# A change to a kernel

A Trainium2 kernel in Tile. Each change is traced through the code before it is run; then its result is given, and at the end why.

## The inputs

The reference program's inputs, by name, type and shape:

~~~text
L0_attn_inputs: float32 [8, 512, 128]
L0_attn_wq0: float32 [128, 128]
L0_attn_wq1: float32 [128, 128]
L0_attn_wk0: float32 [128, 128]
L0_attn_wk1: float32 [128, 128]
L0_attn_wv: float32 [128, 128]
L0_attn_wo: float32 [128, 128]
L0_attn_l0: float32 [8]
L0_attn_l1: float32 [8]
L0_attn_l2: float32 [8]
L0_attn_l3: float32 [8]
L0_attn_ln_w: float32 [16, 8]
L0_attn_ln_b: float32 [16, 8]
L0_ffn_gate_w: float32 [128, 4]
L0_ffn_gate_b: float32 [4]
L0_ffn_sw1: float32 [2, 128, 512]
L0_ffn_sb1: float32 [2, 512]
L0_ffn_sw2: float32 [2, 512, 128]
L0_ffn_sb2: float32 [2, 128]
L0_ffn_rw1: float32 [4, 128, 512]
L0_ffn_rb1: float32 [4, 512]
L0_ffn_rw2: float32 [4, 512, 128]
L0_ffn_rb2: float32 [4, 128]
L1_attn_Wq: float32 [128, 128]
L1_attn_bq: float32 [128]
L1_attn_Wk: float32 [128, 128]
L1_attn_bk: float32 [128]
L1_attn_Wv: float32 [128, 128]
L1_attn_bv: float32 [128]
L1_attn_Wo: float32 [128, 128]
L1_attn_bo: float32 [128]
L1_ffn_router_w: float32 [64, 128]
L1_ffn_correction_bias: float32 [64]
L1_ffn_up_w: float32 [64, 128, 64]
L1_ffn_down_w: float32 [64, 64, 128]
L1_ffn_shared_up_w: float32 [128, 256]
L1_ffn_shared_down_w: float32 [256, 128]
L2_attn_ln_w: float32 [128]
L2_attn_ln_b: float32 [128]
L2_attn_Wq: float32 [128, 128]
L2_attn_Wk: float32 [128, 128]
L2_attn_Wv: float32 [128, 256]
L2_attn_conv_q: float32 [128, 4]
L2_attn_conv_k: float32 [128, 4]
L2_attn_conv_v: float32 [256, 4]
L2_attn_Wb: float32 [128, 4]
L2_attn_Wa: float32 [128, 4]
L2_attn_A_log: float32 [4]
L2_attn_dt_bias: float32 [4]
L2_attn_Wg: float32 [128, 256]
L2_attn_norm_w: float32 [64]
L2_attn_Wo: float32 [256, 128]
L2_ffn_gate_w: float32 [128, 8]
L2_ffn_gate_b: float32 [8]
L2_ffn_w1: float32 [8, 128, 512]
L2_ffn_b1: float32 [8, 512]
L2_ffn_w2: float32 [8, 512, 128]
L2_ffn_b2: float32 [8, 128]
L3_attn_Wq: float32 [128, 1024]
L3_attn_Wk: float32 [128, 1024]
L3_attn_Wv: float32 [128, 1024]
L3_attn_Wo: float32 [1024, 128]
L3_attn_bo: float32 [128]
L3_attn_rel_pos_bias: float32 [16, 128]
L3_ffn_w_gate: int32 [384, 128]
L3_ffn_w_up: int32 [384, 128]
L3_ffn_w_down: int32 [128, 384]
~~~

## The kernel

This version passes the check below. Parts that the changes do not touch are left out, as marked.

~~~python
from contextlib import ExitStack
import concourse.bass as bass
import concourse.tile as tile
from concourse import mybir
from concourse.masks import make_identity
from concourse._compat import with_exitstack
F32 = mybir.dt.float32
I32 = mybir.dt.int32
AF = mybir.ActivationFunctionType
ALU = mybir.AluOpType
AX = mybir.AxisListType
B, S, D = 8, 512, 128
P = 128
NT = S // P
H8 = 16
NEG = -3.0e38
def bcast(ap, axis, n):
    ap = ap.unsqueeze(axis)
    shape = list(ap.shape)
    shape[axis] = n
    return ap.to_broadcast(shape)
@with_exitstack
def tile_kernel(ctx: ExitStack, tc: tile.TileContext, w: dict, out: bass.AP):
    nc = tc.nc
    V, G, A, T = nc.vector, nc.gpsimd, nc.scalar, nc.tensor
    const = ctx.enter_context(tc.tile_pool(name="const", bufs=1))
    xpool = ctx.enter_context(tc.tile_pool(name="xpool", bufs=1))
    wk = None
    sm = ctx.enter_context(tc.tile_pool(name="sm", bufs=4))
# ... lines 30 to 43 stand in the diff
        nc.sync.dma_start(x, w["L0_attn_inputs"][b].rearrange("(t p) d -> p t d", p=P))
        xs.append(x)
    ident = const.tile([P, P], F32, name="ident")
    make_identity(nc, ident)
# ... lines 48 to 51 left out
    G.affine_select(out=lower, in_=lower, compare_op=ALU.is_gt, fill=0.0, base=0,
                    pattern=[[1, 8], [-1, 8]], channel_multiplier=0)
    blk = const.tile([P, 4], F32, name="blk")
    G.memset(blk, 1.0)
    G.affine_select(out=blk, in_=blk, compare_op=ALU.is_ge, fill=0.0, base=0, pattern=[[-32, 4]], channel_multiplier=1)
    G.affine_select(out=blk, in_=blk, compare_op=ALU.is_ge, fill=0.0, base=31, pattern=[[32, 4]], channel_multiplier=-1)
    n_evac = [0]
    def evac(dst, src):
        n_evac[0] += 1
        if n_evac[0] % 2:
            A.copy(dst, src)
        else:
            V.tensor_copy(dst, src)
    def mm(out_, lhsT, rhs, start=True, stop=True):
        T.matmul(out_, lhsT, rhs, start=start, stop=stop)
    def row_bcast(pool, src, n, name):
        t = pool.tile([P, n], F32, name=name)
        nc.sync.dma_start(t, src.partition_broadcast(P))
        return t
    def rsqrt(dst, src, scale, eps):
# ... lines 72 to 74 left out
        V.tensor_scalar(x, src, scale, eps, ALU.mult, ALU.add)
        V.tensor_scalar(dst.bitcast(I32), x.bitcast(I32), 1, None, ALU.logical_shift_right)
        V.tensor_scalar(dst.bitcast(I32), dst.bitcast(I32), -1, 0x5F3759DF, ALU.mult, ALU.add)
        for _ in range(3):
# ... lines 79 to 81 left out
    def layernorm(src, name, tag="xn", bufs=None):
        st = sm.tile([P, NT, 6], F32, tag="lnst", name=f"st{name}")
        mv = sm.tile([P, NT, 2], F32, tag="lnmv", name=f"mv{name}")
        rs = sm.tile([P, NT], F32, tag="lnrs", name=f"rs{name}")
        for t in range(NT):
            V.bn_stats(st[:, t, :], src[:, t, :])
            V.bn_aggr(mv[:, t, :], st[:, t, :])
        rsqrt(rs, mv[:, :, 1], 1.0, 1e-5)
        xn = wk.tile([P, NT, D], F32, tag=tag, name=f"{tag}{name}", bufs=bufs)
        for t in range(NT):
# ... lines 92 to 98 stand in the diff
        evac(dst, pt)
        return dst
    def top(k, wts, E, name, first=None):
        gt = sm.tile([P, NT, E, E], F32, tag="rk1", name=f"gt{name}", bufs=2)
        eq = sm.tile([P, NT, E, E], F32, tag="rk2", name=f"eq{name}", bufs=2)
# ... lines 104 to 108 left out
        rank = sm.tile([P, NT, E], F32, tag="rank", name=f"rank{name}", bufs=2)
        V.tensor_reduce(rank, gt, AX.X, ALU.add)
        if first is not None:
            V.tensor_scalar(first, rank, 0.5, None, ALU.is_lt)
# ... lines 113 to 119 stand in the diff
        V.tensor_tensor(lg, pl[:, 0 : NT * E].rearrange("p (t e) -> p t e", e=E), bcast(gb, 1, NT), ALU.add)
        m = sm.tile([P, NT], F32, tag="lgm", name=f"lgm{name}", bufs=2)
        V.tensor_reduce(m, lg, AX.X, ALU.max)
        V.tensor_tensor(lg, lg, bcast(m, 2, E), ALU.subtract)
        A.activation(lg, lg, AF.Exp)
        V.tensor_reduce(m, lg, AX.X, ALU.add)
        V.reciprocal(m, m)
# ... lines 127 to 157 stand in the diff
        t = pool.tile([P, H8, 32], F32, name=name)
        G.memset(t, 0.0)
        G.tensor_copy(t[:, :, 0:8], raw.rearrange("p (h k) -> p h k", k=8))
        return t
    def columns(pool, parts, n, name):
        raw = wk.tile([P, D], F32, tag="raw", name=f"raw{name}")
        at = 0
# ... lines 165 to 171 stand in the diff
        return dst
    def loaded(pool, shape, src, name, tag=None):
# ... lines 174 to 198 stand in the diff
            t = fw.tile([P, 2, S], F32, tag="fw", name=f"{name}{e}")
            nc.sync.dma_start(t[:, 0, :], w1[e])
            nc.sync.dma_start(t[:, 1, :].rearrange("p (c o) -> p c o", o=D), w2[e].rearrange("(c p) o -> p c o", p=P))
            tiles.append(t)
        return tiles
    def layer0():
# ... lines 205 to 211 stand in the diff
            for n in ("wq0", "wk0", "wq1", "wk1", "wv", "wo"):
                c[n] = loaded(lp, [P, D], w[f"L0_attn_{n}"], f"l0{n}")
            c["gw"] = loaded(lp, [P, 4], w["L0_ffn_gate_w"], "l0gw")
            c["gb"] = row_bcast(lp, w["L0_ffn_gate_b"], 4, "l0gb")
            c["lnw"] = row_bcast(lp, w["L0_attn_ln_w"].rearrange("h k -> (h k)"), D, "l0lnw")
            c["lnb"] = row_bcast(lp, w["L0_attn_ln_b"].rearrange("h k -> (h k)"), D, "l0lnb")
# ... lines 218 to 223 left out
            A.activation(ld, ld, AF.Exp)
# ... lines 225 to 237 left out
            av = psA.tile([P, S], F32, tag="A", name="av0", bufs=1)
# ... lines 239 to 250 left out
            def step(gen, n=1):
                for _ in range(n):
                    next(gen, None)
# ... lines 254 to 257 left out
            with tc.manual_schedule(engines={mybir.EngineType.PE}):
# ... lines 259 to 265 left out
                ffn = ffn0(c)
# ... lines 267 to 270 left out
                for b in range(B):
# ... lines 272 to 287 left out
                    drain(greatest, values, gate, done)
                    done = finish0(b, c)
                drain(ffn, done)
    def score_rows(lp, dram):
        KA, QA = ([[[lp.tile([P, S], F32, name=f"l0{n}A{i}{m}{g}") for g in range(4)] for m in range(2)] for i in range(2)]
                  for n in "kq")
        row = lp.tile([1, H8], F32, name="l0slr")
# ... lines 295 to 333 left out
        at = 0
# ... lines 335 to 343 left out
        xn = layernorm(xs[b], f"0_{b}", bufs=1)
        yield
        xnT = transposed(xn, "xnT", f"xnT0_{b}", bufs=3)
# ... lines 347 to 350 left out
                pp = psS.tile([P, S], F32, tag="S", name=f"p{n}0_{b}_{m}")
# ... lines 352 to 361 left out
        pv = psS.tile([P, S], F32, tag="S", name=f"pv0_{b}")
# ... lines 363 to 375 left out
    def attention0_greatest(b, c):
        KA, QA = c["KA"][b % 2], c["QA"][b % 2]
        mx = {}
        def to_row(i):
            g, m = divmod(i, 2)
            pt = psS.tile([P, S], F32, tag="S", name=f"pmx{b}_{i}")
# ... lines 382 to 388 left out
            mx[i] = sm.tile([P, NT, 4], F32, tag="mx", name=f"mx0_{b}_{i}")
            for qb in range(NT):
                N = (qb + 1) * P
                pss = [psS.tile([P, S], F32, tag="S", name=f"ps0_{b}_{i}_{qb}_{j}") for j in range(4)]
# ... lines 393 to 404 left out
        KA, QA, VT, av = c["KA"][b % 2], c["QA"][b % 2], c["VT"][b % 3], c["av"]
# ... lines 406 to 419 left out
            pt = psS.tile([P, S], F32, tag="S", name=f"pth0_{b}_{i}")
# ... lines 421 to 437 left out
                Pt = [wk.tile([P, 2, S], F32, tag="PT", name=f"PT0_{b}_{i}_{kb}_{k}", bufs=4) for k in range(2)]
                pss = [psS.tile([P, S], F32, tag="S", name=f"pt0_{b}_{i}_{kb}_{j}") for j in range(4)]
# ... lines 440 to 479 left out
        aT = transposed(H2, "hsq", f"aT0_{b}", bufs=1)
        yield
        s_ps = psS.tile([P, S], F32, tag="S", name=f"s0_{b}")
        for t in range(NT):
            mm(s_ps[:, t * P : (t + 1) * P], aT[:, t * P : (t + 1) * P], c["wo"])
        s_sb = wk.tile([P, NT, D], F32, tag="s_sb", name=f"s0sb_{b}", bufs=1)
# ... lines 486 to 489 left out
        pt = psS.tile([P, S], F32, tag="S", name=f"pg0_{b}")
# ... lines 491 to 509 left out
    def ffn0(c):
        N = 24
        C, hs, pos = {}, {}, {}
# ... lines 513 to 515 left out
        def up(b, u):
# ... lines 517 to 521 left out
            ph = psS.tile([P, S], F32, tag="S", name=f"ph0_{b}_{u}")
# ... lines 523 to 528 left out
        def down(b, u):
            e, f = divmod(u, 4)
            if u == 0:
                pos[b] = psA.tile([P, S], F32, tag="O", name=f"po0_{b}", bufs=1)
                mm(pos[b], c["b2"], c["wT"][b], start=True, stop=False)
            mm(pos[b], c["ex"][e][:, 1, f * P : (f + 1) * P], hs.pop((b, u)), start=False, stop=u == N - 1)
            if u == N - 1:
                th = wk.tile([P, S], F32, tag="th", name=f"th0_{b}")
                A.activation(th, pos[b], AF.Tanh, scale=0.5)
                V.scalar_tensor_tensor(th, th, 1.0, pos[b], ALU.add, ALU.mult)
                c["po"][b] = th
        units = [(b, u) for b in range(B) for u in range(N)]
        lag = 2
        for i in range(len(units) + lag):
            if i < len(units):
                up(*units[i])
            if i >= lag:
                down(*units[i - lag])
            yield
    def layer1():
# ... lines 549 to 555 stand in the diff
            for n in "qkvo":
                c["w" + n] = loaded(lp, [P, D], w[f"L1_attn_W{n}"], f"l1w{n}")
            c["bo"], c["bv"] = (row_bcast(lp, w[f"L1_attn_b{n}"], D, f"l1b{n}") for n in "ov")
# ... lines 559 to 563 left out
            for i in range(8):
# ... lines 565 to 569 left out
                ex.append(t)
            c["ex"] = ex
            c["su"] = loaded(lp, [P, 2 * P], w["L1_ffn_shared_up_w"], "l1su")
# ... lines 573 to 588 left out
            av = psA.tile([P, S], F32, tag="A", name="av1", bufs=1)
# ... lines 590 to 593 left out
            def step(gen, n=1):
                for _ in range(n):
                    next(gen, None)
            shared["bias"] = position_rows(lp)
            with tc.manual_schedule(engines={mybir.EngineType.PE}):
# ... lines 599 to 606 left out
                ffn = ffn1(c)
                for _ in attention1_greatest(0, c):
                    step(ffn, 2)
                for b in range(B):
                    values = attention1_values(b, c)
                    greatest = attention1_greatest(b + 1, c) if b + 1 < B else selected(c)
                    inputs, routed = (attention1_inputs(b + 2, c), route(b + 2, c)) if b + 2 < B else (iter(()), iter(()))
# ... lines 614 to 631 left out
        xn = layernorm(xs[b], f"1_{b}", bufs=1)
        yield
        xnT = transposed(xn, "xnT", f"xnT1_{b}", bufs=3)
# ... lines 635 to 639 left out
            pp = psS.tile([P, S], F32, tag="S", name=f"p{n}1_{b}")
# ... lines 641 to 649 left out
        pv = psS.tile([P, S], F32, tag="S", name=f"pv1_{b}")
# ... lines 651 to 657 left out
        pm = psS.tile([P, S], F32, tag="S", name=f"pm{b}")
        for t in range(NT):
            mm(pm[:, H8 * t : H8 * (t + 1)], flat["q"][:, t * P : (t + 1) * P], ks[:, 0:H8])
        at = H8 * b
# ... lines 662 to 670 left out
    def attention1_greatest(b, c):
        KA, QA = c["KA"][b % 2], c["QA"][b % 2]
        nm = {}
# ... lines 674 to 677 left out
            pt = psS.tile([P, S], F32, tag="S", name=f"pnm{b}_{g}")
# ... lines 679 to 684 left out
        for g in range(4):
            nm[g] = wk.tile([P, 4, NT], F32, tag="nm", name=f"nm{b}_{g}")
            for qb in range(NT):
                pss = [psS.tile([P, S], F32, tag="S", name=f"ps1_{b}_{g}_{qb}_{j}") for j in range(4)]
                for j in range(4):
                    rows = slice(32 * j, 32 * j + 32)
# ... lines 691 to 697 left out
    def attention1_values(b, c):
        KA, QA, VT, av = c["KA"][b % 2], c["QA"][b % 2], c["VT"][b % 3], c["av"]
        Hh = c["lp"].tile([P, NT, H8, 8], F32, name=f"H1_{b}")
# ... lines 701 to 710 left out
            pt = psS.tile([P, S], F32, tag="S", name=f"pth1_{b}_{g}")
# ... lines 712 to 717 left out
        for g in range(4):
            for kb in range(NT):
                Pt = [wk.tile([P, 2, S], F32, tag="PT", name=f"PT1_{b}_{g}_{kb}_{i}", bufs=4) for i in range(2)]
                pss = [psS.tile([P, S], F32, tag="S", name=f"pt1_{b}_{g}_{kb}_{j}") for j in range(4)]
                for j in range(4):
                    rows = slice(32 * j, 32 * j + 32)
# ... lines 724 to 730 left out
        while later:
            for f in [later.pop(0) for _ in range(len(later))]:
                f()
    def selected(c):
        lp = c["lp"]
# ... lines 736 to 738 left out
        for at in range(0, n, 8):
            V.max(m8, work)
            if n - at < 8:
                V.memset(m8[:, n - at :], NEG)
            V.match_replace(work, m8, work, NEG)
# ... lines 744 to 750 stand in the diff
        c["M"] = M
    def outputs1(c):
        aTs = {}
        def first(b):
            Hm = wk.tile([P, NT, H8, 8], F32, tag="h", name=f"Hm{b}", bufs=4)
            G.tensor_tensor(Hm, c["H"][b], bcast(c["M"][:, :, H8 * b : H8 * (b + 1)], 3, 8), ALU.mult)
            aTs[b] = transposed(Hm.rearrange("p t h k -> p t (h k)"), "aT", f"aT1_{b}")
        def second(b):
            s_ps = psS.tile([P, S], F32, tag="S", name=f"s1_{b}")
            for t in range(NT):
                mm(s_ps[:, t * P : (t + 1) * P], aTs[b][:, t * P : (t + 1) * P], c["wo"])
            gt = wk.tile([P, NT, D], F32, tag="gt", name=f"gl1_{b}")
            nc.sync.dma_start(gt, c["gs"][b])
            s_sb = wk.tile([P, NT, D], F32, tag="h", name=f"s1sb_{b}", bufs=4)
            V.tensor_tensor(s_sb, s_ps.rearrange("p (t d) -> p t d", d=D), bcast(c["bo"], 1, NT), ALU.add)
            V.tensor_tensor(s_sb, s_sb, gt, ALU.mult)
            G.tensor_tensor(xs[b], xs[b], s_sb, ALU.add)
        for b in range(B + 1):
            if b < B:
                first(b)
            if b:
                second(b - 1)
# ... lines 773 to 779 stand in the diff
        A.activation(sc, pl[:, 0 : NT * 64].rearrange("p (t e) -> p t e", e=64), AF.Tanh, scale=0.5)
        V.tensor_scalar(sc, sc, 0.5, 0.5, ALU.mult, ALU.add)
# ... lines 782 to 785 left out
        m1 = sm.tile([P, NT * 8], F32, tag="m1", name=f"m1{nm}", bufs=2)
        m2 = sm.tile([P, NT * 8], F32, tag="m2", name=f"m2{nm}", bufs=2)
        cnt = sm.tile([P, NT * 8], F32, tag="cnt", name=f"cnt{nm}", bufs=2)
# ... lines 789 to 822 left out
    def ffn1(c):
        N = 34
        C, hs, pos = {}, {}, {}
# ... lines 826 to 836 left out
        def up(b, u):
            if u % 2 == 0:
                weights(b, u + 2)
            ph = psS.tile([P, S], F32, tag="S", name=f"ph1_{b}_{u}")
            mm(ph, next(iter(maps(b, u))), c["xnT"][b])
# ... lines 842 to 847 left out
        def down(b, u):
            if u == 0:
                pos[b] = psA.tile([P, S], F32, tag="O", name=f"po1_{b}", bufs=1)
            mm(pos[b], tuple(maps(b, u))[1], hs.pop((b, u)), start=u == 0, stop=u == N - 1)
            if u == N - 1:
                th = wk.tile([P, S], F32, tag="th", name=f"th1_{b}", bufs=1)
# ... lines 854 to 856 left out
        def gate(b, th):
            pt = psS.tile([P, S], F32, tag="S", name=f"pg1_{b}")
# ... lines 859 to 864 left out
            c["gs"].append(gd)
        units = [(b, u) for b in range(B) for u in range(N)]
        lag = 2
        for i in range(len(units) + lag):
            if i < len(units):
                up(*units[i])
            if i >= lag:
                b, u = units[i - lag]
                th = down(b, u)
                if u == N - 1:
                    ended = (b, th)
                if u == 2 and b or i == len(units) + lag - 1:
                    gate(*ended)
            yield
    CAP = int(1.25 * B * S / 8)
    def layer2():
# ... lines 881 to 887 stand in the diff
            c = dict(lp=lp, dram=dram, units={})
            c["xn_d"] = dram.tile([B * S, D], F32, name="l2xn_d")
# ... lines 890 to 893 left out
            c["gw"] = loaded(lp, [P, 8], w["L2_ffn_gate_w"], "l2gw")
            c["gb"] = row_bcast(lp, w["L2_ffn_gate_b"], 8, "l2gb")
            def step(gen, n=1):
                for _ in range(n):
                    next(gen, None)
            def drain(*gens):
                for gen in gens:
                    for _ in gen:
                        pass
            with tc.manual_schedule(engines={mybir.EngineType.PE}):
# ... lines 904 to 907 left out
                with tc.tile_pool(name="route2", bufs=1) as rp:
# ... lines 909 to 916 left out
                with tc.tile_pool(name="ex2", bufs=1) as ep:
# ... lines 918 to 920 left out
                    N = 2 * NT
# ... lines 922 to 941 left out
        lp = c["lp"]
# ... lines 943 to 978 left out
        lp = c["lp"]
        wc = lp.tile([P, 4, S], F32, name="l2wc")
        for i, (n, k) in enumerate((("k", 0), ("q", 0), ("v", 0), ("v", 1))):
            raw = wk.tile([P, D], F32, tag="th", name=f"l2raw{i}", bufs=2)
# ... lines 983 to 985 left out
            pt = psS.tile([P, S], F32, tag="S", name=f"ptw{i}")
# ... lines 987 to 990 left out
            pt = psS.tile([P, S], F32, tag="S", name=f"ptv{i}")
# ... lines 992 to 999 left out
        wo = loaded(lp, [P, 2, D], w["L2_attn_Wo"].rearrange("(c p) o -> p c o", p=P), "l2wo")
# ... lines 1001 to 1014 left out
        lp = c["lp"]
        c["rs2"] = lp.tile([P, B, NT], F32, name="rs2")
        c["lg"] = lp.tile([P, B * NT, 8], F32, name="l2lg")
        pl = psA.tile([P, S], F32, tag="A", name="pl2", bufs=1)
# ... lines 1019 to 1040 left out
                pt = psS.tile([P, S], F32, tag="S", name=f"pxn2_{b}")
                for t in range(NT):
                    T.transpose(pt[:, t * P : (t + 1) * P], xn[:, t, :], ident)
                xnT = wk.tile([P, S], F32, tag="th", name=f"xnT2_{b}", bufs=2)
# ... lines 1045 to 1051 left out
        N = B * NT
# ... lines 1053 to 1055 left out
        G.iota(iota, pattern=[[1, n40]], base=0, channel_multiplier=0, allow_small_or_imprecise_dtypes=True)
        base = tile_("base", 8)
        G.iota(base, pattern=[[CAP, 8]], base=-8 * CAP - 1, channel_multiplier=0, allow_small_or_imprecise_dtypes=True)
        token = tile_("token", N)
        G.iota(token, pattern=[[P, N]], base=0, channel_multiplier=1, allow_small_or_imprecise_dtypes=True)
# ... lines 1061 to 1088 left out
        pt = psS.tile([P, S], F32, tag="S", name="prk2")
# ... lines 1090 to 1103 left out
        keep, row = b_, a
# ... lines 1105 to 1108 left out
        c["row"] = c["lp"].tile([P, 2, N], I32, name="l2row")
        c["wt"] = c["lp"].tile([P, 2, N], F32, name="l2wt2")
# ... lines 1111 to 1116 left out
            V.tensor_scalar(c["row"][:, i, :], m, 8.0 * CAP + 0.25, None, ALU.add)
            V.tensor_tensor(tmp, wts, first, ALU.mult)
            V.tensor_reduce(c["wt"][:, i, :], tmp, AX.X, ALU.add)
# ... lines 1120 to 1129 left out
        pr = psA.tile([P, S], F32, tag="O", name="pr2", bufs=1)
# ... lines 1131 to 1156 left out
        lp = c["lp"]
# ... lines 1158 to 1174 left out
            pt = [psS.tile([P, S], F32, tag="S", name=f"pxin{e}_{i}") for i in range(2)]
# ... lines 1176 to 1187 left out
                    ph = psS.tile([P, S], F32, tag="S", name=f"ph2_{e}_{f}_{i}")
# ... lines 1189 to 1197 left out
                pe = psS.tile([P, S], F32, tag="S", name=f"pe2_{e}_{first}")
# ... lines 1199 to 1240 left out
        nm = f"2_{u}"
# ... lines 1242 to 1250 left out
        pt = psS.tile([P, S], F32, tag="S", name=f"pnT{nm}")
# ... lines 1252 to 1263 left out
        rows = lambda ch, back: nb[back][:, ch, :]
        pb = psS.tile([P, S], F32, tag="S", name=f"pba{nm}")
# ... lines 1266 to 1271 left out
            pp = psS.tile([P, S], F32, tag="S", name=f"py{nm}_{ch}")
            for back in range(4):
                mm(pp, rows(ch, back), c["wc"][:, 3 - back, :], start=back == 0, stop=back == 3)
            th = wk.tile([P, S], F32, tag="th", name=f"thy{nm}_{ch}", bufs=2)
# ... lines 1276 to 1317 left out
        nm = f"2_{u}"
# ... lines 1319 to 1323 left out
            pp = psS.tile([P, 4, 4, 32], F32, tag="S", name=f"p{n}{nm}")
# ... lines 1325 to 1339 left out
        for _ in range(3):
# ... lines 1341 to 1350 left out
            pp = psS.tile([P, 16, 32], F32, tag="S", name=f"pY{nm}_{n}")
# ... lines 1352 to 1357 left out
            pp = psS.tile([P, 16, 32], F32, tag="S", name=f"pU{nm}_{n}")
# ... lines 1359 to 1374 left out
        A.activation(y, y, AF.Exp, scale=-1.0)
# ... lines 1376 to 1392 left out
        pt = psS.tile([P, S], F32, tag="S", name=f"pgw{u}")
# ... lines 1394 to 1401 left out
        pd = psS.tile([P, S], F32, tag="S", name=f"pd{u}")
# ... lines 1403 to 1407 left out
    def delta_scan(u, c):
# ... lines 1409 to 1413 left out
        for ch in range(4):
            nm = f"2_{u}_{ch}"
            st, Vb = c["st"], r["Vb"][:, ch]
            pk = psA.tile([P, 4, 64], F32, tag="A", name=f"pk{nm}", bufs=1)
# ... lines 1418 to 1439 left out
            po = psS.tile([P, 4, 64], F32, tag="S", name=f"po{nm}")
# ... lines 1441 to 1445 left out
    def delta_output(u, c):
# ... lines 1447 to 1456 left out
        xn = wk.tile([P, 4, D], F32, tag="xnU", name=f"xnr{nm}", bufs=2)
# ... lines 1458 to 1462 left out
        for k in range(2):
            pg = psS.tile([P, S], F32, tag="S", name=f"pg{nm}_{k}")
            mm(pg, c["g"][:, k * P : (k + 1) * P], r["n0"].rearrange("p c i -> p (c i)"))
            th = wk.tile([P, S], F32, tag="th", name=f"thg{nm}_{k}", bufs=2)
# ... lines 1467 to 1471 left out
            for ch in range(4):
                T.transpose(pt[:, ch].rearrange("p s i -> p (s i)"), o[:, ch, 2 * k : 2 * k + 2, :].rearrange("p h k -> p (h k)"), ident)
            x = wk.tile([P, 4, 4, 32], F32, tag="oT", name=f"oT{nm}_{k}", bufs=2)
            V.tensor_tensor(x.rearrange("p s c i -> p c s i"), pt, gg, ALU.mult)
            oT.append(x)
            yield
        s_ps = psS.tile([P, S], F32, tag="S", name=f"s{nm}")
        for s in range(4):
            for k in range(2):
                mm(s_ps[:, s * P : (s + 1) * P], oT[k][:, s].rearrange("p c i -> p (c i)"), c["o"][:, k, :], start=k == 0, stop=k == 1)
        s_sb = wk.tile([P, 4, D], F32, tag="s", name=f"s_sb{nm}", bufs=2)
        V.tensor_tensor(s_sb, s_ps.rearrange("p (s d) -> p s d", d=D), xn, ALU.add)
        nc.sync.dma_start(c["s_d"][u], s_sb.rearrange("p s d -> p (s d)"))
        r["s"] = True
        yield
    def layer3():
# ... lines 1488 to 1506 stand in the diff
        raw = pool.tile([H8, P], F32, name="l3rel")
        nc.sync.dma_start(raw, w["L3_attn_rel_pos_bias"])
        V.memset(row, NEG)
        V.tensor_scalar(row[:, S - P : S], raw, 1.0 / 64.0, None, ALU.mult)
        V.tensor_copy(row[:, 0 : S - P], row[:, S - P : S - P + 1].to_broadcast([H8, S - P]))
        flat = keep.tile([H8, P * n], F32, name="l3flat")
        nc.sync.dma_start(flat.rearrange("h (p n) -> h p n", n=n), bcast(row, 1, P))
        return flat
    def position_bias(pool, flat):
        n = S + P
        bias = pool.tile([P, H8, S], F32, name="l3bias")
        skewed = flat[:, 0 : P * (n - 1)].rearrange("h (p n) -> p h n", n=n - 1)
        nc.sync.dma_start(bias, skewed[:, :, P - 1 : P - 1 + S])
        return bias
    def dequantised(pool, src, name):
        raw = pool.tile([P, 3, P], I32, tag="rawi", name=f"rawi{name}")
        if src.shape[0] == P:
            nc.sync.dma_start(raw, src.rearrange("o (c p) -> o c p", p=P))
        else:
            nc.sync.dma_start(raw, src.rearrange("(c p) d -> p c d", p=P))
# ... lines 1527 to 1617 stand in the diff
    import concourse.bacc as _bacc
    import concourse.tile as _tile
# ... lines 1620 to 1623 left out
    for name, a in inputs.items():
# ... lines 1625 to 1632 left out
~~~

## The check

Each version is built for the chip and then run in the instruction-level simulator with its race detector on. The run must end, and the outputs must be finite and agree with the reference within bounds. A version can fail by a data race, a semaphore race, a deadlock, NaN or inf, wrong values, a read of memory that it has not written, or a refusal by the build. The simulator fills memory that was never written with NaN and refuses most reads of bytes that still belong to an earlier tile. Tile gives a tile its slot at its first write; tiles of one tag take their slots in the order in which the code first writes them, while other ready work may be reordered; a deadlock over slots is found when the kernel is built. The race detector takes semaphore waits and drains, with what follows from them, as order. Queue order serves between TensorE's matmuls and transposes, except in the row-tile case below; on another engine it does not order a compute instruction's write after an earlier compute instruction's read, whatever the distance. It also counts as data races, when nothing orders them, two engines on one PSUM bank and 32-partition quadrant, reads included; two matmuls from different row tiles of one tiling mode into one bank and quadrant; and two Pool instructions in which different Q7 cores both read or both write the same 16 partitions, the cores being counted from each operand's start partition. A wait on an engine's compute instruction covers its earlier compute instructions. Most reads of SBUF or PSUM bytes last written under another tensor's name are refused, padding included.

## Change 1, to the kernel above

~~~diff
--- before.py
+++ after.py
@@ -30,14 +30,8 @@
     fw = None
     keep = ctx.enter_context(tc.tile_pool(name="keep", bufs=1, space=bass.MemoryType.DRAM))
     shared = {}
-    psS = psT = psA = None
-    Ttag = "T"
-    def psum_pools(lx, n, shared=False):
-        nonlocal psS, psT, psA, Ttag
-        pool = lambda k, bufs: lx.enter_context(tc.tile_pool(name=f"ps{k}{n}", bufs=bufs, space=bass.MemoryType.PSUM))
-        psS = pool("S", 6 if shared else 4)
-        psT, Ttag = (psS, "S") if shared else (pool("T", 2), "T")
-        psA = pool("A", 2)
+    psS = ctx.enter_context(tc.tile_pool(name="psS", bufs=6, space=bass.MemoryType.PSUM))
+    psA = ctx.enter_context(tc.tile_pool(name="psA", bufs=1, space=bass.MemoryType.PSUM))
     xs = []
     for b in range(B):
         x = xpool.tile([P, NT, D], F32, tag=f"x{b}", name=f"x{b}")
@@ -92,7 +86,7 @@
             V.tensor_scalar(xn[:, t, :], src[:, t, :], mv[:, t, 0:1], rs[:, t : t + 1], ALU.subtract, ALU.mult)
         return xn
     def transposed(src, tag, name, pool=None, bufs=None):
-        pt = psT.tile([P, S], F32, tag=Ttag, name=f"pt{name}")
+        pt = psS.tile([P, S], F32, tag="S", name=f"pt{name}")
         for t in range(NT):
             T.transpose(pt[:, t * P : (t + 1) * P], src[:, t, :], ident)
         dst = (pool or wk).tile([P, S], F32, tag=tag, name=name, bufs=bufs)
@@ -113,7 +107,7 @@
         V.tensor_scalar(rank, rank, k - 0.5, None, ALU.is_lt)
         return rank
     def softmax_gate(xnT, gw, gb, E, name):
-        pl = psT.tile([P, S], F32, tag=Ttag, name=f"pl{name}")
+        pl = psS.tile([P, S], F32, tag="S", name=f"pl{name}")
         for t in range(NT):
             mm(pl[:, t * E : (t + 1) * E], xnT[:, t * P : (t + 1) * P], gw)
         lg = sm.tile([P, NT, E], F32, tag="lg", name=f"lg{name}", bufs=2)
@@ -127,31 +121,12 @@
         V.tensor_tensor(lg, lg, bcast(m, 2, E), ALU.mult)
         return lg
     def weights_T(wts, E, name):
-        pt = psT.tile([P, S], F32, tag=Ttag, name=f"pw{name}")
+        pt = psS.tile([P, S], F32, tag="S", name=f"pw{name}")
         for t in range(NT):
             T.transpose(pt[0:E, t * P : (t + 1) * P], wts[:, t, :], ident)
         wT = wk.tile([64, S], F32, tag="wT", name=f"wT{name}")
         evac(wT[0:E, :], pt[0:E, :])
         return wT[0:E, :]
-    def gated(b, po, s_ps, name, s_bias=None, s_add=None):
-        s_sb = s_add
-        if s_add is None:
-            s_sb = wk.tile([P, NT, D], F32, tag="s_sb", name=f"s{name}")
-        s3 = s_ps.rearrange("p (t d) -> p t d", d=D)
-        if s_bias is not None:
-            V.tensor_tensor(s_sb, s3, bcast(s_bias, 1, NT), ALU.add)
-        elif s_add is not None:
-            V.tensor_tensor(s_sb, s3, s_add, ALU.add)
-        else:
-            evac(s_sb, s3)
-        th = wk.tile([P, S], F32, tag="th", name=f"th{name}")
-        A.activation(th, po, AF.Tanh, scale=0.5)
-        V.scalar_tensor_tensor(th, th, 1.0, po, ALU.add, ALU.mult)
-        pt = psT.tile([P, S], F32, tag=Ttag, name=f"pg{name}")
-        for t in range(NT):
-            T.transpose(pt[:, t * P : (t + 1) * P], th[:, t * P : (t + 1) * P], ident)
-        V.scalar_tensor_tensor(s_sb, pt.rearrange("p (t d) -> p t d", d=D), 0.5, s_sb, ALU.mult, ALU.mult)
-        G.tensor_tensor(xs[b], xs[b], s_sb, ALU.add)
     def padded(pool, src, name):
         raw = wk.tile([P, D], F32, tag="raw", name=f"raw{name}")
         nc.sync.dma_start(raw, src)
@@ -165,7 +140,7 @@
         for src, k in parts:
             nc.sync.dma_start(raw[at : at + k, :], src)
             at += k
-        pt = psT.tile([P, S], F32, tag=Ttag, name=f"ptc{name}")
+        pt = psS.tile([P, S], F32, tag="S", name=f"ptc{name}")
         T.transpose(pt[:, 0:n], raw[0:n, :], ident[0:n, 0:n])
         dst = pool.tile([P, n], F32, name=name)
         evac(dst, pt[:, 0:n])
@@ -174,25 +149,6 @@
         t = pool.tile(shape, F32, name=name, tag=tag or name)
         nc.sync.dma_start(t, src)
         return t
-    def values(xnT, wv, name, bias=None):
-        v = wk.tile([P, NT, S], F32, tag="v", name=f"v{name}", bufs=1)
-        for t in range(NT):
-            pv = psS.tile([P, S], F32, tag="S", name=f"pv{name}_{t}")
-            mm(pv, xnT[:, t * P : (t + 1) * P], wv.rearrange("p h k -> p (h k)"))
-            if bias is None:
-                evac(v[:, t, :], pv)
-            else:
-                V.tensor_tensor(v[:, t, :], pv, bias, ALU.add)
-        return v
-    def weighted_values(pool, av, Pt, v, col, width, row, qb, nk, name):
-        pt = psT.tile([P, S], F32, tag=Ttag, name=f"ptp{name}")
-        for kb in range(nk):
-            T.transpose(pt[:, kb * P : (kb + 1) * P], Pt[:, kb * P : (kb + 1) * P], ident)
-        PT = pool.tile([P, S], F32, tag="PT", name=f"PT{name}", bufs=4)
-        evac(PT[:, : nk * P], pt[:, : nk * P])
-        for kb in range(nk):
-            mm(av[row : row + width, qb * P : (qb + 1) * P], v[:, kb, col : col + width],
-               PT[:, kb * P : (kb + 1) * P], start=kb == 0, stop=kb == nk - 1)
     def ffn_weights(w1, w2, n, name):
         tiles = []
         for e in range(n):
@@ -205,7 +161,6 @@
         nonlocal wk
         with ExitStack() as lx:
             lp = lx.enter_context(tc.tile_pool(name="l0", bufs=1))
-            psum_pools(lx, 0, shared=True)
             wk = lx.enter_context(tc.tile_pool(name="wk0", bufs=2))
             dram = lx.enter_context(tc.tile_pool(name="dram0", bufs=2, space=bass.MemoryType.DRAM))
             c = dict(lp=lp, dram=dram)
@@ -549,7 +504,6 @@
         nonlocal wk
         with ExitStack() as lx:
             lp = lx.enter_context(tc.tile_pool(name="l1", bufs=1))
-            psum_pools(lx, 1, shared=True)
             wk = lx.enter_context(tc.tile_pool(name="wk1", bufs=2))
             dram = lx.enter_context(tc.tile_pool(name="dram1", bufs=2, space=bass.MemoryType.DRAM))
             c = dict(lp=lp, dram=dram)
@@ -744,7 +698,7 @@
             yield
         V.tensor_scalar(work, work, NEG, None, ALU.is_equal)
         M = lp.tile([P, NT, P], F32, name="M")
-        pt = psT.tile([P, S], F32, tag=Ttag, name="ptM")
+        pt = psS.tile([P, S], F32, tag="S", name="ptM")
         for t in range(NT):
             T.transpose(pt[:, t * P : (t + 1) * P], work[:, t * P : (t + 1) * P], ident)
         evac(M, pt.rearrange("p (t c) -> p t c", c=P))
@@ -773,7 +727,7 @@
     def route(b, c):
         nm = f"1_{b}"
         xnT, cb = c["xnT"][b], c["cb"]
-        pl = psT.tile([P, S], F32, tag=Ttag, name=f"pl{nm}")
+        pl = psS.tile([P, S], F32, tag="S", name=f"pl{nm}")
         for t in range(NT):
             mm(pl[:, t * 64 : (t + 1) * 64], xnT[:, t * P : (t + 1) * P], c["rw"])
         sc = wk.tile([P, NT, 64], F32, tag="sc", name=f"sc{nm}", bufs=1)
@@ -881,7 +835,6 @@
         nonlocal wk, fw
         with ExitStack() as lx:
             lp = lx.enter_context(tc.tile_pool(name="l2", bufs=1))
-            psum_pools(lx, 2, shared=True)
             fw = lx.enter_context(tc.tile_pool(name="fw2", bufs=3))
             wk = lx.enter_context(tc.tile_pool(name="wk2", bufs=1))
             dram = lx.enter_context(tc.tile_pool(name="dram2", bufs=1, space=bass.MemoryType.DRAM))
@@ -1488,19 +1441,161 @@
         nonlocal wk
         with ExitStack() as lx:
             lp = lx.enter_context(tc.tile_pool(name="l3", bufs=1))
-            psum_pools(lx, 3)
             wk = lx.enter_context(tc.tile_pool(name="wk3", bufs=2))
-            wq, wkk, wv = (loaded(lp, [P, 1024], w[f"L3_attn_W{n}"], f"l3w{n}") for n in "qkv")
-            wo = loaded(lp, [P, 8, D], w["L3_attn_Wo"].rearrange("(g p) o -> p g o", p=P), "l3wo")
-            bias = position_bias(lp, shared["bias"])
-            bo = row_bcast(lp, w["L3_attn_bo"], D, "l3bo")
-            gT, uT, dT = (dequantised(lp, w[f"L3_ffn_w_{n}"], n) for n in ("gate", "up", "down"))
-            for b in range(B):
-                xn = layernorm(xs[b], f"3_{b}")
-                xnT = transposed(xn, "xnT", f"xnT3_{b}")
-                s_ps = attention3(b, xnT, lp, wq, wkk, wv, wo, bias)
-                po = ffn3(b, xnT, gT, uT, dT)
-                gated(b, po, s_ps, f"3_{b}", s_bias=bo)
+            c = dict(lp=lp, xnT={}, v={}, qk={}, P={}, PT={}, th={}, s={})
+            for n in "vqk":
+                c["w" + n] = loaded(lp, [P, 1024], w[f"L3_attn_W{n}"], f"l3w{n}")
+            c["bias"] = position_bias(lp, shared["bias"])
+            c["wo"] = loaded(lp, [P, 8, D], w["L3_attn_Wo"].rearrange("(g p) o -> p g o", p=P), "l3wo")
+            G.tensor_scalar(c["wq"], c["wq"], 1.0 / 64.0, 0.0, ALU.mult, ALU.add)
+            bo = lp.tile([1, NT, D], F32, name="l3bo")
+            for t in range(NT):
+                nc.sync.dma_start(bo[:, t, :], w["L3_attn_bo"].rearrange("(o d) -> o d", o=1))
+            c["bo"] = bo.rearrange("o t d -> o (t d)")
+            one = lp.tile([1, P], F32, name="l3one")
+            G.memset(one, 1.0)
+            c["one"] = one
+            c["gT"], c["uT"], c["dT"] = (dequantised(lp, w[f"L3_ffn_w_{n}"], n) for n in ("gate", "up", "down"))
+            def step(gen, n=1):
+                for _ in range(n):
+                    next(gen, None)
+            groups = [(b, g) for b in range(B) for g in range(8)]
+            stages = ((5, transposed3), (6, summed3))
+            with tc.manual_schedule(engines={mybir.EngineType.PE}):
+                inputs = inputs3(0, c)
+                for _ in inputs:
+                    pass
+                for n in "qk":
+                    project3(n, *groups[0], c)
+                ffn, done = iter(()), iter(())
+                for r in range(4 * len(groups) + 9):
+                    i, new = r % 4, r // 4
+                    if new < len(groups):
+                        b, g = groups[new]
+                        if g == 0 and i == 0:
+                            inputs = inputs3(b + 1, c) if b + 1 < B else iter(())
+                            ffn = ffn3(b, c)
+                        scores3(b, g, i, c)
+                    for lag, stage in stages:
+                        if 0 <= r - lag < 4 * len(groups):
+                            stage(*groups[(r - lag) // 4], (r - lag) % 4, c)
+                    at = r - 12
+                    if at >= 0 and at % 4 == 0 and at // 4 < len(groups):
+                        projected3(*groups[at // 4], c)
+                        if groups[at // 4][1] == 7:
+                            done = finish3(groups[at // 4][0], c)
+                    if i < 2 and new + 1 < len(groups):
+                        project3("qk"[i], *groups[new + 1], c)
+                    elif i == 2:
+                        step(ffn)
+                    else:
+                        step(inputs, 2)
+                    step(done)
+                for gen in (ffn, done):
+                    for _ in gen:
+                        pass
+    def inputs3(b, c):
+        xn = layernorm(xs[b], f"3_{b}", bufs=1)
+        yield
+        yield
+        c["xnT"][b] = transposed(xn, "xnT", f"xnT3_{b}")
+        yield
+        v = c["v"][b] = wk.tile([P, NT, 1024], F32, tag="v3", name=f"v3_{b}")
+        for t in range(NT):
+            for i in range(2):
+                pv = psS.tile([P, S], F32, tag="S", name=f"pv3_{b}_{t}_{i}")
+                mm(pv, c["xnT"][b][:, t * P : (t + 1) * P], c["wv"][:, i * S : (i + 1) * S])
+                evac(v[:, t, i * S : (i + 1) * S], pv)
+                yield
+    def project3(n, b, g, c):
+        pp = psS.tile([P, S], F32, tag="S", name=f"p{n}3_{b}_{g}")
+        mm(pp, c["w" + n][:, g * P : (g + 1) * P], c["xnT"][b])
+        t = c["qk"][n, b, g] = wk.tile([P, S], F32, tag=f"{n}T", name=f"{n}T3_{b}_{g}")
+        evac(t, pp)
+    def scores3(b, g, qb, c):
+        N = (qb + 1) * P
+        nm = f"3_{b}_{g}_{qb}"
+        if qb == 0:
+            for j in range(2):
+                c["P"][b, g, j] = wk.tile([P, 10 * P], F32, tag="P", name=f"P3_{b}_{g}_{j}", bufs=6)
+        at = qb * (qb + 1) // 2 * P
+        Ps = [c["P"][b, g, j][:, at : at + N] for j in range(2)]
+        mx = sm.tile([P, 2], F32, tag="mx", name=f"mx{nm}")
+        l = sm.tile([P, 2], F32, tag="l", name=f"l{nm}")
+        qT, kT = (c["qk"][n, b, g] for n in "qk")
+        pss = [psS.tile([P, S], F32, tag="S", name=f"ps{nm}_{j}") for j in range(2)]
+        for j in range(2):
+            rows = slice(64 * j, 64 * j + 64)
+            mm(pss[j][:, :N], qT[rows, qb * P : (qb + 1) * P], kT[rows, :N])
+        for j in range(2):
+            V.tensor_tensor_reduce(Ps[j], pss[j][:, :N], c["bias"][:, 2 * g + j, (3 - qb) * P :], 1.0, NEG,
+                                   ALU.add, ALU.max, mx[:, j : j + 1])
+        V.tensor_scalar(mx, mx, -1.0, None, ALU.mult)
+        for j in range(2):
+            A.activation(Ps[j], Ps[j], AF.Exp, bias=mx[:, j : j + 1], accum_out=l[:, j : j + 1])
+        V.reciprocal(l, l)
+        for j in range(2):
+            G.tensor_scalar(Ps[j], Ps[j], l[:, j : j + 1], 1.0, ALU.mult, ALU.mult)
+    def transposed3(b, g, kb, c):
+        for j in range(2):
+            Pt = c["P"][b, g, j]
+            pt = psS.tile([P, S], F32, tag="S", name=f"ptp3_{b}_{g}_{kb}_{j}")
+            for qb in range(kb, NT):
+                at = (qb * (qb + 1) // 2 + kb) * P
+                T.transpose(pt[:, qb * P : (qb + 1) * P], Pt[:, at : at + P], ident)
+            x = c["PT"][b, g, j, kb] = wk.tile([P, S], F32, tag="PT", name=f"PT3_{b}_{g}_{kb}_{j}", bufs=4)
+            evac(x[:, kb * P :], pt[:, kb * P :])
+    def summed3(b, g, kb, c):
+        if kb == 0:
+            c["av"] = psA.tile([P, S], F32, tag="A", name=f"av3_{b}_{g}", bufs=1)
+        for j in range(2):
+            at = slice(kb * P, S)
+            h = 2 * g + j
+            mm(c["av"][64 * j : 64 * j + 64, at], c["v"][b][:, kb, 64 * h : 64 * h + 64], c["PT"][b, g, j, kb][:, at],
+               start=kb == 0, stop=kb == NT - 1)
+        if kb == NT - 1:
+            x = c["aT"] = wk.tile([P, S], F32, tag="aT", name=f"aT3_{b}_{g}")
+            evac(x, c["av"])
+    def projected3(b, g, c):
+        if g == 0:
+            c["s"][b] = psA.tile([P, S], F32, tag="O", name=f"s3_{b}", bufs=1)
+            mm(c["s"][b], c["one"], c["bo"], stop=False)
+        for t in range(NT):
+            mm(c["s"][b][:, t * P : (t + 1) * P], c["aT"][:, t * P : (t + 1) * P], c["wo"][:, g, :],
+               start=False, stop=g == 7 and t == NT - 1)
+        if g == 7:
+            s_sb = c["s"][b, "sb"] = wk.tile([P, NT, D], F32, tag="s_sb", name=f"s3sb_{b}")
+            A.copy(s_sb, c["s"][b].rearrange("p (t d) -> p t d", d=D))
+    def ffn3(b, c):
+        xnT = c["xnT"][b]
+        hs = []
+        for k in range(3):
+            pg = psS.tile([P, S], F32, tag="S", name=f"pg3_{b}_{k}")
+            mm(pg, c["gT"][:, k, :], xnT)
+            pu = psS.tile([P, S], F32, tag="S", name=f"pu3_{b}_{k}")
+            mm(pu, c["uT"][:, k, :], xnT)
+            h = wk.tile([P, S], F32, tag="h", name=f"h3_{b}_{k}", bufs=3)
+            A.activation(h, pg, AF.Tanh, scale=0.5)
+            V.scalar_tensor_tensor(h, h, 1.0, pg, ALU.add, ALU.mult)
+            V.scalar_tensor_tensor(h, pu, 0.5, h, ALU.mult, ALU.mult)
+            hs.append(h)
+            yield
+        po = psS.tile([P, S], F32, tag="S", name=f"po3_{b}")
+        for k in range(3):
+            mm(po, c["dT"][:, k, :], hs[k], start=k == 0, stop=k == 2)
+        th = c["th"][b] = wk.tile([P, S], F32, tag="th", name=f"th3_{b}")
+        A.activation(th, po, AF.Tanh, scale=0.5)
+        V.scalar_tensor_tensor(th, th, 1.0, po, ALU.add, ALU.mult)
+        yield
+    def finish3(b, c):
+        pt = psS.tile([P, S], F32, tag="S", name=f"pgt3_{b}")
+        for t in range(NT):
+            T.transpose(pt[:, t * P : (t + 1) * P], c["th"][b][:, t * P : (t + 1) * P], ident)
+        s_sb = c["s"][b, "sb"]
+        V.scalar_tensor_tensor(s_sb, pt.rearrange("p (t d) -> p t d", d=D), 0.5, s_sb, ALU.mult, ALU.mult)
+        G.tensor_tensor(xs[b], xs[b], s_sb, ALU.add)
+        nc.sync.dma_start(out[b].rearrange("(t p) d -> p t d", p=P), xs[b])
+        yield
     def position_rows(pool):
         n = S + P
         row = pool.tile([H8, n], F32, name="l3row")
@@ -1527,91 +1622,17 @@
         f = pool.tile([P, 3, P], F32, tag="rawf", name=f"rawf{name}")
         V.tensor_copy(f, raw)
         V.tensor_scalar(f, f, 1.0 / 127.0, None, ALU.mult)
-        pt = psT.tile([P, S], F32, tag=Ttag, name=f"pti{name}")
+        pt = psS.tile([P, S], F32, tag="S", name=f"pti{name}")
         for k in range(3):
             T.transpose(pt[:, k * P : (k + 1) * P], f[:, k, :], ident)
         dst = pool.tile([P, 3, P], F32, name=f"l3{name}")
         evac(dst, pt[:, 0 : 3 * P].rearrange("p (c o) -> p c o", o=P))
         return dst
-    def attention3(b, xnT, lp, wq, wkk, wv, wo, bias):
-        v = lp.tile([P, NT, 1024], F32, tag="v3", name=f"v3_{b}")
-        for t in range(NT):
-            for i in range(2):
-                pv = psS.tile([P, S], F32, tag="S", name=f"pv3_{b}_{t}_{i}")
-                mm(pv, xnT[:, t * P : (t + 1) * P], wv[:, i * S : (i + 1) * S])
-                evac(v[:, t, i * S : (i + 1) * S], pv)
-        aT = lp.tile([P, 8, S], F32, tag="aT3", name=f"aT3_{b}")
-        waiting = []
-        def scores(g, qb, qT, kT, av):
-            N = (qb + 1) * P
-            nm = f"3_{b}_{g}_{qb}"
-            mx = sm.tile([P, 2], F32, tag="mx", name=f"mx{nm}")
-            l = sm.tile([P, 2], F32, tag="l", name=f"l{nm}")
-            Ps = []
-            for j in range(2):
-                ps = psS.tile([P, S], F32, tag="S", name=f"ps{nm}_{j}")
-                mm(ps[:, :N], qT[64 * j : 64 * j + 64, qb * P : (qb + 1) * P], kT[64 * j : 64 * j + 64, :N])
-                Pt = wk.tile([P, S], F32, tag="P", name=f"P{nm}_{j}", bufs=6)
-                V.tensor_tensor_reduce(Pt[:, :N], ps[:, :N], bias[:, 2 * g + j, (3 - qb) * P :], 1.0, NEG,
-                                       ALU.add, ALU.max, mx[:, j : j + 1])
-                Ps.append(Pt)
-            V.tensor_scalar(mx, mx, -1.0, None, ALU.mult)
-            for j in range(2):
-                A.activation(Ps[j][:, :N], Ps[j][:, :N], AF.Exp, bias=mx[:, j : j + 1], accum_out=l[:, j : j + 1])
-            V.reciprocal(l, l)
-            for j in range(2):
-                G.tensor_scalar(Ps[j][:, :N], Ps[j][:, :N], l[:, j : j + 1], 1.0, ALU.mult, ALU.mult)
-            def rest():
-                for j in range(2):
-                    weighted_values(lp, av, Ps[j], v, 64 * (2 * g + j), 64, 64 * j, qb, qb + 1, f"{nm}_{j}")
-                if qb == NT - 1:
-                    evac(aT[:, g, :], av)
-            waiting.append(rest)
-            if len(waiting) > 1:
-                waiting.pop(0)()
-        for g in range(8):
-            qk = []
-            for wt, nm in ((wq, "q"), (wkk, "k")):
-                pp = psS.tile([P, S], F32, tag="S", name=f"p{nm}3_{b}_{g}")
-                mm(pp, wt[:, g * P : (g + 1) * P], xnT)
-                t = wk.tile([P, S], F32, tag=f"{nm}T", name=f"{nm}T3_{b}_{g}")
-                if nm == "q":
-                    A.mul(t, pp, 1.0 / 64.0)
-                else:
-                    evac(t, pp)
-                qk.append(t)
-            av = psA.tile([P, S], F32, tag="A", name=f"av3_{b}_{g}")
-            for qb in range(NT):
-                scores(g, qb, qk[0], qk[1], av)
-        waiting.pop(0)()
-        s_ps = psA.tile([P, S], F32, tag="A", name=f"s3_{b}")
-        for t in range(NT):
-            for g in range(8):
-                mm(s_ps[:, t * P : (t + 1) * P], aT[:, g, t * P : (t + 1) * P], wo[:, g, :], start=g == 0, stop=g == 7)
-        return s_ps
-    def ffn3(b, xnT, gT, uT, dT):
-        po = psA.tile([P, S], F32, tag="A", name=f"po3_{b}")
-        hs = []
-        for k in range(3):
-            pg = psS.tile([P, S], F32, tag="S", name=f"pg3_{b}_{k}")
-            mm(pg, gT[:, k, :], xnT)
-            pu = psS.tile([P, S], F32, tag="S", name=f"pu3_{b}_{k}")
-            mm(pu, uT[:, k, :], xnT)
-            h = wk.tile([P, S], F32, tag="h", name=f"h3_{b}_{k}", bufs=3)
-            A.activation(h, pg, AF.Tanh, scale=0.5)
-            V.scalar_tensor_tensor(h, h, 1.0, pg, ALU.add, ALU.mult)
-            V.scalar_tensor_tensor(h, pu, 0.5, h, ALU.mult, ALU.mult)
-            hs.append(h)
-        for k in range(3):
-            mm(po, dT[:, k, :], hs[k], start=k == 0, stop=k == 2)
-        return po
     with tc.tile_pool(name="fw", bufs=8) as fw:
         layer0()
         layer1()
     layer2()
     layer3()
-    for b in range(B):
-        nc.sync.dma_start(out[b].rearrange("(t p) d -> p t d", p=P), xs[b])
 _OUT = (B, S, D)
 def kernel(**inputs):
     import numpy as _np
~~~

### Trace

1. The hunks in order:
   - `psum_pools` goes. One `psS` (`bufs=6`) and one `psA` (`bufs=1`) now live for the whole kernel.
   - `transposed`, `softmax_gate`, `weights_T`, `columns`, `selected`, `route` and `dequantised` take tag "S" of `psS`.
   - `gated`, `values` and `weighted_values` go.
   - The layer 0, 1 and 2 calls to `psum_pools` go.
   - Layer 3 is rewritten as a pipeline under `manual_schedule` of PE. Its `wk` tags are xn, xnT, v3, qT, kT, P, PT, aT, h, th and s_sb, with PSUM tags S, A and O.
   - `attention3`, the old `ffn3` and the final output loop go.

2. Do the banks still fit? Tag S takes 6. In `psA`, tags A and O take one each, and every printed `psA.tile` says `bufs=1`. The total is 8 banks of 2 KiB, the count the Trainium skill's PSUM page gives. Layers 0 to 2 had S=6 with A and O at 1 each and already used S for `psT`, so their rotation is unchanged except across layer borders. There, a new layer's first S tile follows the last reader of the old layer's tile whose slot it takes, and that reader needs nothing from the new layer. Whether unprinted lines still name `psT` or a removed helper is not visible, and nothing printed does.

3. SBUF in layer 3, in KiB per partition:
   - `lp`: weights 12, bias 32, wo 4, bo 2, one 0.5, rawi and rawf 3, dequantised 4.5, giving 58.
   - `wk`: xn 2, xnT 4, v3 32, qT and kT 8, P 6×5=30, PT 8, aT 4, h 6, th 4, s_sb 4, giving 102.
   - `xpool` adds 16; `const` and `sm` hold small tiles.

   About 176 plus those small tiles stands against roughly 208, so there is room.

4. Index arithmetic of P. `at = qb * (qb + 1) // 2 * P` gives 0, 128, 384 and 768; the widths are 128, 256, 384 and 512, ending at 1280 = 10·P. `transposed3` with kb=0 reads blocks 0, 1, 3 and 6. With kb=2 it reads qb=2 at block 5 and qb=3 at block 8. With kb=3 it reads block 9. All lie inside written ranges, and each is the key block kb of query block qb. It fills `pt[:, kb*P:]`, `evac` copies the same span, and `summed3` reads `slice(kb * P, S)`. No unwritten column is read. The bias slice `(3 - qb) * P :` has length (qb+1)·128, equal to N.

5. Are stages ordered by data? Group n scores at r=4n..4n+3, transposes at 4n+5..4n+8, sums at 4n+6..4n+9 and projects at 4n+12. For n=0: scores 0–3, transposes 5–8, sums 6–9, projection 12. For n=63: scores 252–255, sums to 261, projection at 264. `range(4 * len(groups) + 9)` ends at 264, so the last projection runs. `c["aT"]` is replaced at 4n+13, after projection n at 4n+12, so the projection takes its own group's tile.

6. Could a slot wait close a cycle with the manual PE order?
   - P: six slots are three groups. Group n+3 writes at 4n+12; the last transpose of n is at 4n+8.
   - PT: two tiles per step, four slots. The tiles of kb reuse those of kb-2, summed one step earlier.
   - qT, kT: group n+1 is projected at 4n and 4n+1 into the slots of n-1, last read at 4n-1.
   - aT: n reuses n-2, read at 4n+4, before 4n+9.
   - A bank: `av` n+1 starts at 4n+10, after the evac at 4n+9.
   - O bank: `s` of b starts at 32b+12; the previous batch is copied at 32b+8.
   - S banks: every tile's readers need only earlier PE work.

   Each PE instruction waits on readers of earlier PE output, so no cycle forms.

7. Batch crossing. `inputs3(b+1)` starts at r=32b and takes two steps at each i=3. Step 3, which makes xnT, falls at 32b+7; step 4 is there too and writes the first v3 part. Does v3 overwrite batch b-1 too soon? Its last sum is for group 8b-1 at 4(8b-1)+9 = 32b+5, issued before 32b+7, and Tile makes the write wait for it. Step 11 finishes v at 32b+23. The first projection of batch b+1 is at 32b+28, the first sum at 32b+38. The xnT slot of b-1 was last read by `ffn3(b-1)`, whose four steps ended at 32(b-1)+14. All inputs exist in time.

8. `ffn3(b)` stores `c["th"][b]` at 32b+14; `finish3(b)` reads it at 32b+40, before th of b+2 needs the slot at 32b+78. The h tag's three slots are released by the `po` matmuls before the next batch. One `step(done)` runs the entire `finish3` body, output DMA included, and batch 7 is stepped at r=264. Removing the final loop therefore leaves no batch unwritten, and `xs[b]` is stored after its Pool add by Tile's tracking.

9. Accumulation in `av`. Column tiles at partitions 0 and 64 touch quadrants 0–1 and 2–3. The kb=0 start of each covers all 512 columns. The PSUM page of the Trainium skill clears bits only in quadrants written, so j=1's start leaves j=0's sum alone. Later kb add to set bits. `stop` has no hardware effect by that page. All four use K=128, so no second row tile enters.

10. Accumulation in `s`. The first matmul has K=1, `c["one"]` [1,128] against [1,512], start true: it writes the bias to every element and sets the bits. Eight groups then add with `start=False`. Does K=1 beside K=128 count as two row tiles of one mode? The K=1 matmul occupies a small row tile and the others the full array, so they are not of one mode and queue order serves. The same shape stands in `down`, where `c["b2"]` with `wT` of at most 64 rows precedes K=128. `stop` comes with g=7, t=3, before the ACT copy.

11. Score matmuls with rows 0–63 and 64–127 are different row tiles, but `pss[0]` and `pss[1]` are separate banks. When a bank is reused by the other row tile, the new write waits for the DVE read, which waited for the old matmul. That chain orders them.

12. Operands and values. Pool touches only SBUF: wq in place, `one`, P times l, and the add into `xs[b]`. DVE instructions have at most one PSUM tensor input each: in `h` it is `pg`, then `pu`; in the gate it is `po`, then `pt`. `bo` is filled by four DMAs of [1,128] before its matmul and `one` by memset. wq scaled by 1/64 replaces the scale on q; the bias row already carries 1/64. The gate keeps its 0.5 factor, and the added `bo` arrives through the PE before the product, as earlier. Nothing changes numerically beyond rounding.

13. The riskiest new access is the v3 slot rewritten at 32b+7 after its last reader at 32b+5. It closes by `step(inputs, 2)` falling at i=3 together with `bufs=2`. No fault was found in printed lines; the remainder of risk is unprinted use of removed names. The forecast is that the version passes.

Verdict before the run: it passes the check (chance of passing: 87 in 100).

### Result

The version passed the check. It also gave the right result on a Trainium2 chip.

## Why change 1 passed

A near version read memory that it had not written, or went out of bounds:

~~~text
RuntimeError: Attempt to read data for sbuf tensor PT3_0_0_1_0_34592 (id: 4339) accessed memory that's potentially conflicting with
  - U2_7_3_34147 (line 1403, id: 4267)
~~~

From that version to this one (the hunks that bear on the fault; 15 others are left out):

~~~diff
--- before.py
+++ after.py
@@ -1558,5 +1544,5 @@
                 at = (qb * (qb + 1) // 2 + kb) * P
                 T.transpose(pt[:, qb * P : (qb + 1) * P], Pt[:, at : at + P], ident)
-            x = c["PT"][b, g, j] = wk.tile([P, S], F32, tag="PT", name=f"PT3_{b}_{g}_{kb}_{j}", bufs=4)
+            x = c["PT"][b, g, j, kb] = wk.tile([P, S], F32, tag="PT", name=f"PT3_{b}_{g}_{kb}_{j}", bufs=4)
             evac(x[:, kb * P :], pt[:, kb * P :])
     def summed3(b, g, kb, c):
@@ -1566,5 +1552,5 @@
             at = slice(kb * P, S)
             h = 2 * g + j
-            mm(c["av"][64 * j : 64 * j + 64, at], c["v"][b][:, kb, 64 * h : 64 * h + 64], c["PT"][b, g, j][:, at],
+            mm(c["av"][64 * j : 64 * j + 64, at], c["v"][b][:, kb, 64 * h : 64 * h + 64], c["PT"][b, g, j, kb][:, at],
                start=kb == 0, stop=kb == NT - 1)
         if kb == NT - 1:
~~~

The delicate place is the handover from `transposed3` to `summed3`. `stages = ((5, transposed3), (6, summed3))` runs both in one trip, the transpose first. At r=6, `transposed3(0, 0, 1, c)` makes PT3_0_0_1_0, then `summed3(0, 0, 0, c)` needs the tile of kb=0, made at r=5. The passing code keeps them apart with `c["PT"][b, g, j, kb]`, and `bufs=4` holds both steps' two tiles.

The near version stored under `c["PT"][b, g, j]`, so the r=6 transpose replaced the entry. The sum for kb=0 then read columns 0 to 511 of the kb=1 tile, of which `evac(x[:, kb * P :], pt[:, kb * P :])` writes only 128 to 511. Columns 0 to 127 still held an older tile's bytes. The message names PT3_0_0_1_0 as the tensor read and U2_7_3, a tile of an earlier layer by its name, as the conflict. This fits exactly. The deciding rule, refusal of bytes that belong to an earlier tile, is the check's and the message's; the overwrite of the key follows from the code.

The trace in hindsight. The forecast was right. Step 4 decided most: it matched the written span `pt[:, kb*P:]` with the read `slice(kb * P, S)`, which holds only when both mean the same tile. No step tested the dictionary key against the order of the two stages within a trip; step 5 did that kind of check for `aT` only. Step 13 named the v3 slot as riskiest, away from the place where the near version broke. Step 7 is false in "The xnT slot of b-1 was last read by `ffn3(b-1)`": `project3` for its group 7 reads it at 32(b-1)+24 and +25, that is until 32b-7, still before 32b+7. The result settles the doubts on removed names, SBUF space, and step 10's K=1 matmul, whose row-tile argument was a guess.

To carry over. When a pipeline passes tiles between stages through a dictionary, list the order of the stages within one trip and check that the key separates the tile just made from the one still to be read, before matching column ranges.
